# A change to a kernel

A Trainium2 kernel in raw Bass. Each change is traced through the code before it is run; then its result is given, and at the end why.

## The inputs

The reference program's inputs, by name, type and shape:

~~~text
x: float32 [3125, 256]
src: int32 [50000]
dst: int32 [50000]
edge_weight: float32 [50000]
L0_gnn_W_static: float32 [3, 64, 64]
L0_gnn_b_static: float32 [3, 64]
L0_gnn_W1: float32 [256, 128]
L0_gnn_b1: float32 [128]
L0_gnn_W2: float32 [128, 64]
L0_gnn_b2: float32 [64]
L0_gnn_W_aggr: float32 [256, 256]
L0_gnn_b_aggr: float32 [256]
L0_ffn_gate_w: float32 [256, 8]
L0_ffn_gate_b: float32 [8]
L0_ffn_w1: float32 [8, 256, 1024]
L0_ffn_b1: float32 [8, 1024]
L0_ffn_w2: float32 [8, 1024, 256]
L0_ffn_b2: float32 [8, 256]
L1_gnn_W1: float32 [256, 256]
L1_gnn_b1: float32 [256]
L1_gnn_W2: float32 [256, 256]
L1_gnn_b2: float32 [256]
L1_gnn_gamma: float32 [256]
L1_gnn_beta: float32 [256]
L1_ffn_gamma: float32 [256]
L1_ffn_beta: float32 [256]
L1_ffn_Wr: float32 [256, 8]
L1_ffn_br: float32 [8]
L1_ffn_W1: float32 [8, 256, 512]
L1_ffn_b1: float32 [8, 512]
L1_ffn_W2: float32 [8, 512, 256]
L1_ffn_b2: float32 [8, 256]
~~~

## The kernel

This version passes the check below. Parts that the changes do not touch are left out, as marked.

~~~python
from contextlib import ExitStack, contextmanager
import concourse.bass as bass
from concourse import mybir
F32 = mybir.dt.float32
BF16 = mybir.dt.bfloat16
F16 = mybir.dt.float16
I32 = mybir.dt.int32
U32 = mybir.dt.uint32
ALU = mybir.AluOpType
ACT = mybir.ActivationFunctionType
AX = mybir.AxisListType
N, D, E = 3125, 256, 50000
P = 125
T = N // P
NB = T * T
EC = E // P
C0 = 64
# ... lines 18 to 35 left out
    def sem(name):
        sems.append(nc.alloc_semaphore(name=unique(name)))
        return sems[-1]
# ... lines 39 to 44 left out
J = 18
# ... lines 46 to 58 left out
def sort_edges(nc, g):
    ROWS, B = E // P, 4
    Q = ROWS // B
# ... lines 62 to 65 left out
    with stage(nc) as (ctx, sem):
        sb = lambda n, s, d: ctx.enter_context(nc.sbuf_tensor(unique(n), s, d))
        bank = [ctx.enter_context(nc.psum_tensor(unique(f"bank_a{k}"), [128, 512], F32)) for k in range(8)]
        ids_i, w = sb("ids_i", [Q, 2, B * P], I32), sb("w_a", [Q, B * P], F32)
        ids, part = sb("ids", [Q, 2, B * P], F32), sb("part_a", [Q, 2, B * P], F32)
# ... lines 71 to 85 left out
        x, stats, small = g.x_in, sb("stats0", [P, T, 6], F32), sb("small0", [P, 4, T], F32)
        rest = sb("left0", [P, T, C0], F32)
        HID, BOTH, CHUNK = 128, D + C0, 5
# ... lines 89 to 91 left out
        skip, both = sb("skip_a", [P, 2 * CHUNK, D], F32), sb("both_a", [P, 2, T, C0], F32)
# ... lines 93 to 98 left out
        bucket_read, hot_ready, based = sem("bucket_read"), sem("hot_ready_a"), sem("based")
        pair_ready, pair_used = sem("pair_ready"), sem("pair_used")
        placed_ready, placed_sum = sem("placed_ready"), sem("placed_sum")
        rows_done, var_ready, rstd_ready, scale_ready = (sem(k) for k in ("rows_done0", "var_ready0", "rstd_ready0", "scale_ready0"))
        cleared, nn_in = sem("cleared_a"), sem("nn_in")
# ... lines 104 to 106 left out
        normal, part_ready, rest_ready = sem("normal"), sem("part_ready0"), sem("rest_ready0")
# ... lines 108 to 118 left out
        with nc.Block() as block:
            @block.sync
            def _(sp):
# ... lines 122 to 128 left out
                sp.wait_ge(cleared, 1)
                sp.dma_start(low[C0:128, 0:D], g.L0_gnn_W_aggr[C0:128, :]).then_inc(nn_in, 16)
                sp.dma_start(low[0:C0, D:BOTH], g.L0_gnn_W_static[0]).then_inc(nn_in, 16)
                for m in range(T // CHUNK):
                    sp.wait_ge(nn_out_read, (m + 1) * CHUNK)
                    r = m % 2 * CHUNK
                    move(sp, g.skip[:, m * CHUNK:(m + 1) * CHUNK, :], skip[:, r:r + CHUNK, :], skip_out[m % 2])
# ... lines 136 to 140 left out
            def _(pool):
                G = nc.gpsimd
                for out, pattern, base, by_lane in ((limits, [[P, T]], 0, 0), (nth_row, [[1, J]], 0, 0),
                                                    (row_no, [[1, B]], 0, B), (tile_no, [[1, T]], 1, 0)):
                    G.iota(out[:], pattern=pattern, base=base, channel_multiplier=by_lane,
                           allow_small_or_imprecise_dtypes=True).then_inc(consts, 1)
                G.memset(low[:], 0.0).then_inc(cleared, 1)
                G.memset(ones16[:], 1.0).then_inc(ones_set, 1)
                pool.wait_ge(ones_set, 1)
                G.affine_select(out=tri[:], in_=ones16[0:P, 0:P], compare_op=ALU.is_gt, fill=0.0, base=0,
                                pattern=[[1, P]], channel_multiplier=-1).then_inc(consts, 1)
# ... lines 152 to 162 stand in the diff
                A = nc.scalar
                act.dma_start(ids_i[:, 0, :], by_row(g.src)).then_inc(src_in, 16)
                weights = row_field[:].rearrange("q f b e -> q f (b e)")[:, W0:W0 + 3, :]
                act.wait_ge(w_in, 16)
                A.copy(weights[:, 0], w[:]).then_inc(weight_part, 1)
                for k in range(1, 3):
                    act.wait_ge(weight_left, k)
                    A.copy(weights[:, k], left[:]).then_inc(weight_part, 1)
                for n, f in enumerate((SRC, DST, W0, W0 + 1, W0 + 2)):
                    act.wait_ge(selected, n + 3)
                    A.copy(field[:, :, :, f, :], per_tile(f)[:, :, :, None].to_broadcast([P, J, T, 2])).then_inc(field_ready, 1)
                root(nc, act, small[:, 1, :], small[:, 3, :], var_ready, rstd_ready)
                act.wait_ge(scale_ready, 1)
# ... lines 176 to 191 stand in the diff
                    for t in range(t0, t0 + k):
                        act.wait_ge(nn_out, t + 1)
                        if t >= 2 * CHUNK:
                            act.wait_ge(skip_out[t // CHUNK % 2], t // (2 * CHUNK) * 32)
                        A.copy(skip[:, t % (2 * CHUNK), :], bank[7][0:P, 0:D])
                        A.copy(both[:, :, t, :], bank[7][0:P, D:D + 2 * C0].rearrange("p (a c) -> p a c", a=2)
                               ).then_inc(nn_out_read, 1)
                act.wait_ge(pair_used, J)
                for b in range(4, 7):
                    keep_slots(A.copy, b)
            @block.tensor
            def _(pe):
# ... lines 204 to 226 left out
                mm.then_inc(based, 1)
                def turn_two(q):
                    t0, k = TWOS[q]
                    pe.wait_ge(normal, t0 + k)
# ... lines 231 to 254 left out
                def beside(n):
# ... lines 256 to 258 left out
                    elif k == 1:
                        hidden_two(q)
# ... lines 261 to 267 stand in the diff
                for j in range(J):
                    pe.wait_ge(pair_ready, 2 * j + 2)
                    for d in range(T):
                        slot = (j - FROM) * (T // STRETCH) + d // STRETCH
                        while d % STRETCH == 0 and begun < pieces and begun * slots < pieces * (slot + 1):
                            beside(begun)
                            begun += 1
# ... lines 275 to 284 left out
            def _(dve):
# ... lines 286 to 297 left out
                V.tensor_scalar_add(part[:], part[:], ROUND).then_inc(dve_step, 1)
# ... lines 299 to 304 left out
                tiles = row_field[:, SRC_TILE:SRC_TILE + 2].rearrange("q f b e -> q f (b e)")
                V.tensor_scalar(tiles, part[:], -ROUND, 1.0, ALU.add, ALU.add).then_inc(tiles_ready, 1)
                dve.wait_ge(weight_part, 1)
                weights = row_field[:].rearrange("q f b e -> q f (b e)")[:, W0:W0 + 3, :]
                V.tensor_tensor(left[:], w[:], weights[:, 0], ALU.subtract).then_inc(weight_left, 1)
# ... lines 310 to 314 left out
                V.tensor_tensor(left[:], left[:], weights[:, 1], ALU.subtract).then_inc(weight_left, 1)
# ... lines 316 to 327 left out
                for t in range(T):
                    V.bn_stats(stats[:, t, :], x[:, t, :]).then_inc(rows_done, 1)
                dve.wait_ge(rows_done, T)
# ... lines 331 to 337 left out
                V.scalar_tensor_tensor(out=var, in0=var, scalar=1.0 / D, in1=dif, op0=ALU.mult,
                                       op1=ALU.add).then_inc(var_ready, 1)
                dve.wait_ge(hot_ready, J // SIX)
# ... lines 341 to 348 left out
                dve.wait_ge(based, 1)
# ... lines 350 to 375 left out
                for j in range(1, J):
                    rank_of(j)
                    if j >= 2:
# ... lines 379 to 384 stand in the diff
                dve.wait_ge(pair_used, J)
                for b in range(4):
# ... lines 387 to 402 left out
def rank_edges(nc, g):
    G = 16
# ... lines 405 to 407 left out
    with stage(nc) as (ctx, sem):
# ... lines 409 to 414 left out
        ones_nb, before, rest = (scratch([P, P], BF16) for _ in range(3))
        hot, junk = scratch([P, G, 2, HB], BF16), scratch([P, 2, 2, HB], BF16)
        rank = scratch([P, G], F32)
        most, one = scratch([P, 1], F32), scratch([1, 2], F32)
# ... lines 419 to 424 left out
        with nc.Block() as block:
            @block.sync
            def _(sp):
                sp.dma_start(src_i, g.src.rearrange("(p t) -> p t", p=P)).then_inc(edges_in, 16)
                sp.dma_start(dst_i, g.dst.rearrange("(p t) -> p t", p=P)).then_inc(edges_in, 16)
                sp.dma_start(tmp, g.edge_weight.rearrange("(p t) -> p t", p=P)).then_inc(edges_in, 16)
                sp.wait_ge(ranked, 1)
                sp.dma_start(g.edge_rec, rec.rearrange("p t k -> p (t k)")).then_inc(edges_out, 16)
                sp.dma_start(g.edge_key, keyp).then_inc(edges_out, 16)
                sp.dma_start(g.edge_rank, ranks).then_inc(edges_out, 16)
                sp.wait_ge(edges_out, 48)
            @block.gpsimd
            def _(pool):
                pool.iota(iota_nb, pattern=[[HB, 2], [1, HB]], base=0, channel_multiplier=0,
                          allow_small_or_imprecise_dtypes=True).then_inc(consts, 1)
                pool.memset(ones_nb, 1.0).then_inc(ones_set, 1)
                pool.wait_ge(ones_set, 1)
                pool.affine_select(out=before, in_=ones_nb, compare_op=ALU.is_gt, fill=0.0, base=0,
                                   pattern=[[1, P]], channel_multiplier=-1).then_inc(consts, 1)
                pool.affine_select(out=rest, in_=ones_nb, compare_op=ALU.is_ge, fill=0.0, base=0,
                                   pattern=[[-1, P]], channel_multiplier=1).then_inc(consts, 1)
            @block.scalar
            def _(act):
                act.wait_ge(edges_in, 48)
                nc.scalar.copy(rec[:, :, 0], tmp).then_inc(w_placed, 1)
            @block.vector
            def _(dve):
# ... lines 452 to 480 left out
                def keep(i, h, first):
                    dve.wait_ge(rank_read, i * G + W * h + W)
                    V.tensor_copy(ranks[:, bass.ds(i * G + W * h, W)], rank[:, W * h:W * h + W]).then_inc(ranks_kept, 1)
                    dve.wait_ge(ranks_kept, i * (G // W) + h + 1)
# ... lines 485 to 497 left out
                dve.sem_inc(ranked)
# ... lines 499 to 537 left out
            def _(dve):
                nc.vector.memset(zero[:], 0.0).then_inc(zeroed, 1)
                nc.vector.memset(g.room[:], 0.0)
                nc.vector.memset(g.xr[:], 0.0)
                nc.vector.memset(g.deg[:], 0.0)
                nc.vector.memset(g.dyn[:], 0.0)
            @block.sync
            def _(sp):
                sp.wait_ge(zeroed, 1)
                for t in range(T):
                    for c in range(N // NB):
                        at = slice(t * P, (t + 1) * P), slice(c * NB, (c + 1) * NB)
                        sp.dma_start(g.weights[at[0], at[1]], zero[:]).then_inc(stored, 16)
                        sp.dma_start(g.high[at[0], at[1]], zero16[:, 0:NB]).then_inc(stored, 16)
                sp.wait_ge(stored, 2 * 16 * T * (N // NB))
# ... lines 553 to 560 left out
def inverse_root(nc, dve, step, value, rooted, tmp, done):
    dve.wait_ge(done, 1)
    step(nc.vector.reciprocal(tmp, rooted))
    step(nc.vector.tensor_tensor(tmp, tmp, value, ALU.mult))
    step(nc.vector.tensor_tensor(tmp, tmp, rooted, ALU.add))
# ... lines 566 to 579 stand in the diff
    step(V.tensor_tensor(var, stats[:, :, 2], stats[:, :, 5], ALU.add))
    step(V.tensor_scalar_mul(mean, mean, 0.5))
    step(V.tensor_tensor(dif, dif, dif, ALU.mult))
    step(V.tensor_scalar(dif, dif, 0.25, EPS, ALU.mult, ALU.add))
    V.scalar_tensor_tensor(out=var, in0=var, scalar=1.0 / D, in1=dif, op0=ALU.mult, op1=ALU.add).then_inc(var_ready, 1)
    inverse_root(nc, dve, step, var, mean2, dif, rstd_ready)
    with dve.Fori(0, T // FEW) as m:
        for u in range(FEW):
            t = m * FEW + u
            if scale is None:
                V.tensor_scalar(one(xn, t), one(x, t), mean[:, bass.ds(t, 1)], var[:, bass.ds(t, 1)], ALU.subtract,
                                ALU.mult).then_inc(rows_done, 1)
            else:
                V.scalar_tensor_tensor(out=one(xn, t), in0=one(x, t), scalar=mean[:, bass.ds(t, 1)], in1=scale,
                                       op0=ALU.subtract, op1=ALU.mult).then_inc(halfway, 1)
        if scale is not None:
            for u in range(FEW):
                t = m * FEW + u
                dve.wait_ge(halfway, t + 1)
                V.scalar_tensor_tensor(out=one(xn, t), in0=one(xn, t), scalar=var[:, bass.ds(t, 1)], in1=shift,
                                       op0=ALU.mult, op1=ALU.add).then_inc(rows_done, 1)
    dve.wait_ge(rows_done, 2 * T)
# ... lines 602 to 607 left out
def load_slots(nc, g):
    CH = NB // P
    with stage(nc) as (ctx, sem):
        sb = lambda n, s, d: ctx.enter_context(nc.sbuf_tensor(unique(n), s, d))
        raw = sb("raw_slots", [P, CH, P, 2], F32)
        turned = [ctx.enter_context(nc.psum_tensor(unique(f"turned{k}"), [P, 2, 512], F32)) for k in range(2)]
# ... lines 614 to 616 left out
        whole = g.h[:].rearrange("p t c -> p (t c)")[:, 0:NB]
# ... lines 618 to 620 left out
            def _(sp):
                sp.dma_start(raw[:].rearrange("q c e k -> q c (e k)"),
                             g.slots.rearrange("(c q e) k -> q c (e k)", c=CH, q=P)).then_inc(slots_in, 16)
            @block.tensor
            def _(pe):
                pe.wait_ge(slots_in, 16)
                for k in range(2):
                    for c in range(CH):
                        out = turned[k][:, c // 4, (c % 4) * P:(c % 4 + 1) * P]
                        nc.tensor.transpose(out, raw[:, c, :, k], g.ident[0:P, 0:P]).then_inc(turned_done, 1)
            @block.vector
            def _(dve):
                step = Step(dve, dve_step)
                dve.wait_ge(turned_done, 2 * CH)
                for c, (lo, hi) in enumerate(((0, 4 * P), (4 * P, NB))):
                    step(nc.vector.tensor_copy(whole[:, lo:hi], turned[0][:, c, 0:hi - lo]))
                    step(nc.vector.tensor_copy(code[:, lo:hi], turned[1][:, c, 0:hi - lo]))
                step(nc.vector.tensor_scalar(field[:, 0, :], code[:], 7, None, ALU.logical_shift_right))
                step(nc.vector.tensor_scalar(field[:, 1, :], code[:], 127, None, ALU.bitwise_and))
                step(nc.vector.tensor_scalar_add(g.slot_ids[:], field[:], 1.0))
                step(nc.vector.memset(g.slot_deg[:, :, 3:4], 1.0))
                split3(nc, step, whole, lambda k: g.slot_deg[:, :, k], left[:])
def build_blocks(nc, g):
    R = 2
    C = P + 1
    with stage(nc) as (ctx, sem):
        sb = lambda n, s, d: ctx.enter_context(nc.sbuf_tensor(unique(n), s, d))
# ... lines 648 to 657 left out
        hot_ready, weighted = sem("hot_ready_b"), sem("weighted")
# ... lines 659 to 707 left out
            def _(pool):
                def row(s, v, i, first):
                    for j in range(NG):
                        n, r, k = s * NG + j, (v * NG + j) % R, GROUPS[j]
                        if not (first and j < R):
                            pool.wait_ge(blocks, n - R + 1)
                        nc.gpsimd.tensor_copy(degs[:, r, 0:k, :], marks(s, j)[:, 4 * k:12 * k].rearrange(
                            "p (f u z) -> p u f z", f=4, z=2)[:, :, :, 0]).then_inc(degs_ready, 1)
                rows(pool, row)
# ... lines 717 to 734 left out
            def _(sp):
                def row(s, v, i, first):
                    for j in range(NG):
                        n, r, k, lo = s * NG + j, (v * NG + j) % R, GROUPS[j], BASES[j] * P
                        sp.wait_ge(ev_w, n + 1)
                        for p0, p1 in PARTS:
                            sp.dma_start(g.weights[bass.ds(s * P + p0, p1 - p0), lo:lo + k * P],
                                         strip[p0:p1, r, 0:k, :].rearrange("p u e -> p (u e)")).then_inc(strip_out[r], 16)
                rows(sp, row)
                for r in range(R):
                    sp.wait_ge(strip_out[r], (T * NG + 1 - r) // R * 32)
# ... lines 746 to 798 left out
def turn_tiles(nc, pe, rows, width, psum, ident, wait_free, turned, rows_done=None, before=0,
               then=None):
# ... lines 801 to 817 left out
def static_messages(nc, g):
    CHUNK = 5
    with stage(nc) as (ctx, sem):
        sb = lambda n, s, d: ctx.enter_context(nc.sbuf_tensor(unique(n), s, d))
# ... lines 822 to 824 left out
        deg_ready, root_done, dve_step = sem("deg_ready"), sem("root_done_s"), sem("dve_step_s")
        scaled_ready, part_ready, left_ready, own_done = sem("scaled_ready_s"), sem("part_ready_s"), sem("left_ready_s"), sem("own_done")
        NM = T // CHUNK
# ... lines 828 to 830 left out
        with nc.Block() as block:
            @block.sync
            def _(sp):
                move(sp, scaled, g.both[:, 0], product_in)
                sp.dma_start(g.b_static[:], g.L0_gnn_b_static[None, :, :].to_broadcast([P, 3, C0])).then_inc(rest_in, 16)
                sp.dma_start(g.w_static[:], g.L0_gnn_W_static.rearrange("k i o -> i k o")).then_inc(rest_in, 16)
                sp.dma_start(g.b2[:], g.L0_gnn_b2[None, :].to_broadcast([P, C0])).then_inc(rest_in, 16)
                move(sp, g.h, g.both[:, 1], rest_in)
                sp.wait_ge(rest_in, 80)
            @block.scalar
            def _(act):
                root(nc, act, g.dinv_s[:], rooted[:], deg_ready, root_done)
                def part(m, k):
                    if k == 0:
                        act.wait_ge(scaled_ready, m + 1)
                    else:
                        act.wait_ge(left_ready, lefts.index((m, k)) + 1)
                    nc.scalar.copy(g.parts[0][:, at(m), k, :], scaled[:, at(m), :]).then_inc(part_ready, 1)
                for m, k in order:
                    part(m, k)
            @block.vector
            def _(dve):
# ... lines 853 to 857 left out
                def start(m):
                    whole, own, dinv = scaled[:, at(m), :], g.own[:, at(m), :], g.dinv_s[:, at(m), None].to_broadcast(shape)
                    V.tensor_tensor(whole, whole, dinv, ALU.mult).then_inc(scaled_ready, 1)
                    dve.wait_ge(scaled_ready, m + 1)
                    V.tensor_tensor(own, whole, dinv, ALU.mult).then_inc(own_done, 1)
                def subtract(m, k):
                    dve.wait_ge(part_ready, order.index((m, k - 1)) + 1)
                    dve.wait_ge(own_done, m + 1)
                    V.tensor_tensor(scaled[:, at(m), :], scaled[:, at(m), :], g.parts[0][:, at(m), k - 1, :],
                                    ALU.subtract).then_inc(left_ready, 1)
# ... lines 868 to 873 left out
                dve.wait_ge(own_done, NM)
                V.tensor_tensor(g.own[:], g.own[:], g.b_static[:, 0:1, :].to_broadcast([P, T, C0]),
                                ALU.add).then_inc(own_done, 1)
                dve.wait_ge(own_done, NM + 1)
def clear_rows(nc, pool, zero, out, cleared, done):
    nc.gpsimd.memset(zero[:], 0.0).then_inc(cleared, 1)
    pool.wait_ge(cleared, 1)
# ... lines 881 to 888 left out
def static_sums(nc, g, i):
    now, after = g.parts[i % 2], g.parts[(i + 1) % 2]
    with stage(nc) as (ctx, sem):
        sb = lambda n, s, d: ctx.enter_context(nc.sbuf_tensor(unique(n), s, d))
# ... lines 893 to 896 left out
        aggregated, agg_read, before_relu, h_ready = sem("aggregated"), sem("agg_read"), sem("before_relu"), sem("h_ready")
        h_turned, turn_read, multiplied = sem("h_turned_s"), sem("turn_read_s"), sem("multiplied_s")
# ... lines 899 to 904 stand in the diff
            for d in range(T + 3):
                body(d, d % 2)
        within = lambda n: 0 <= n < T
        again = lambda n: n >= 2
# ... lines 909 to 919 stand in the diff
            def _(pe):
# ... lines 921 to 948 left out
            def _(act):
# ... lines 950 to 955 left out
                def take_turned(n, b):
# ... lines 957 to 959 left out
                    nc.scalar.copy(hT[:, b, :], p_turn[b][0:C0, 0:P]).then_inc(turn_read, 1)
# ... lines 961 to 967 left out
            def _(dve):
# ... lines 969 to 981 left out
                def split(n, b):
                    whole, c = scaled[:, b, :], [0]
# ... lines 984 to 988 left out
                    split3(nc, step, whole, lambda k: after[:, n, k, :], left[:])
                    V.scalar_tensor_tensor(out=g.own[:, n, :], in0=whole, scalar=g.dinv_s[:, n:n + 1],
                                           in1=g.b_static[:, i + 1, :], op0=ALU.mult, op1=ALU.add).then_inc(split_step, 1)
                def body(d, b):
                    if within(d):
# ... lines 994 to 1001 stand in the diff
    xr, skip = g.xr, g.room[:, 0:2 * T * D].bitcast(F32).rearrange("p (t c) -> p t c", t=T)
    with stage(nc) as (ctx, sem):
        sb = lambda n, s, d: ctx.enter_context(nc.sbuf_tensor(unique(n), s, d))
        ps = lambda n, k: [ctx.enter_context(nc.psum_tensor(unique(f"{n}{b}"), [128, 512], F32)) for b in range(k)]
        summed, hT = sb("summed_l", [P, 2, 2, C0], F32), sb("hT_l", [C0, 2, P], F32)
        wa, ba = sb("wa_l", [C0, D], F32), sb("ba_l", [P, D], F32)
        p_agg, p_turn, p_out = ps("p_agg_l", 2), ps("p_turn_l", 2), ps("p_out_l", RING)
        aggregated, agg_read, before_relu, h_ready = sem("aggregated_l"), sem("agg_read_l"), sem("before_relu_l"), sem("h_ready_l")
        turned, turn_read, out_done, out_read = sem("turned_l"), sem("turn_read_l"), sem("out_done_l"), sem("out_read_l")
# ... lines 1011 to 1017 stand in the diff
        tiles = lambda k: range(begun(k - 1), begun(k))
        with nc.Block() as block:
            @block.sync
            def _(sp):
                sp.dma_start(wa[:], g.L0_gnn_W_aggr[0:C0, :]).then_inc(wa_in, 16)
                sp.dma_start(ba[:], g.L0_gnn_b_aggr[None, :].to_broadcast([P, D])).then_inc(ba_in, 16)
                sp.wait_ge(aggregated, FIRST)
                for c in range(NM):
                    move(sp, xr[:, part(c), :], g.x.rearrange("(t p) d -> p t d", p=P)[:, part(c), :], x_in[c])
# ... lines 1027 to 1039 stand in the diff
                    pe.wait_ge(h_ready, q + 1)
                    if q >= 2:
                        pe.wait_ge(turn_read, q - 1)
                    nc.tensor.transpose(p_turn[q % 2][0:C0, 0:P], row(g.h, q), g.ident[0:P, 0:P]).then_inc(turned, 1)
                def multiply(q):
                    pe.wait_ge(turn_read, q + 1)
                    if q >= RING:
                        pe.wait_ge(out_read, q - RING + 1)
# ... lines 1048 to 1055 left out
                for k in range(T):
# ... lines 1057 to 1063 left out
                    if k == 0:
                        pe.wait_ge(wa_in, 16)
                    if begun(k) > begun(k - 1):
                        turn_and_multiply(begun(k - 1), begun(k))
                turn_and_multiply(begun(T - 1), T)
            @block.scalar
            def _(act):
                for q in range(T):
                    act.wait_ge(turned, q + 1)
                    if q >= 2:
                        act.wait_ge(out_done, q - 1)
                    nc.scalar.copy(hT[:, q % 2, :], p_turn[q % 2][0:C0, 0:P]).then_inc(turn_read, 1)
            @block.vector
            def _(dve):
                V = nc.vector
                def update(k, b):
# ... lines 1080 to 1083 left out
                    V.scalar_tensor_tensor(out=summed[:, b, 1, :], in0=summed[:, b, 0, :], scalar=g.dinv_s[:, k:k + 1],
                                           in1=row(g.own, k), op0=ALU.mult, op1=ALU.add).then_inc(before_relu, 1)
# ... lines 1086 to 1091 stand in the diff
                    V.tensor_tensor(xr[:, part(c), :], xr[:, part(c), :], skip[:, part(c), :], ALU.add).then_inc(based, 1)
                def add(q):
                    dve.wait_ge(based, q // FEW + 1)
# ... lines 1095 to 1114 stand in the diff
        rec, keyp, rank = sb("rec_x", [P, EC, 2], F32), sb("keyp_x", [P, EC], F32), sb("rank_x", [P, EC], F32)
        low, at = sb("low_x", [P, EC], F32), sb("at_x", [P, EC], U32)
# ... lines 1117 to 1120 left out
        with nc.Block() as block:
            @block.sync
            def _(sp):
                sp.dma_start(rec[:].rearrange("p t k -> p (t k)"), g.edge_rec).then_inc(edges_in, 16)
                sp.dma_start(keyp[:], g.edge_key).then_inc(edges_in, 16)
                sp.dma_start(rank[:], g.edge_rank).then_inc(edges_in, 16)
                sp.wait_ge(blanked, 2)
                sp.dma_start(g.slots.rearrange("(p n) k -> p (n k)", p=P),
                             blank[:].rearrange("p n k -> p (n k)")).then_inc(blank_out, 16)
# ... lines 1130 to 1152 left out
            def _(pool):
                bound = pool.to_reg(NB * P - 1)
                pool.wait_ge(blank_out, 16)
                with pool.Fori(0, EC // 4) as i:
                    pool.wait_ge(four_ready, i + 1)
                    pool.sem_inc(go)
# ... lines 1159 to 1166 left out
        sb = lambda n, s, d: ctx.enter_context(nc.sbuf_tensor(unique(n), s, d))
# ... lines 1168 to 1240 left out
            def _(pe):
                def body(s, d, n, counts, begin):
                    pe.wait_ge(hot, n + 1)
                    nc.tensor.matmul(p_w[:, 0:P], src32[:], dst32[:], start=True, stop=True)
                    nc.tensor.matmul(p_c[:, 0:P], src16[:], dst16[:], start=True, stop=True)
                    nc.tensor.matmul(p_t[:, 0:P], dst16[:], src16[:], start=True, stop=True)
                    nc.tensor.matmul(p_deg[:, 0:4], dst16[:], degs[:], start=True, stop=True).then_inc(product, 1)
                    pe.wait_ge(turned_ready, n + 1)
                    nc.tensor.matmul(p_dyn[:, 0:3 * C0], turned[:], xrow[:], start=True, stop=True).then_inc(dyn_done, 1)
                buckets(pe, body)
# ... lines 1251 to 1262 left out
def add_high_counts(nc, g, i):
    rounds = nc.values_load(g.rounds[0:1, 0:1], min_val=1, max_val=2)
    with nc.If(rounds > 1):
        nc.all_engine_barrier()
        with stage(nc) as (ctx, sem):
            high = ctx.enter_context(nc.sbuf_tensor(unique("high_y"), [P, P], BF16))
            part = ctx.enter_context(nc.sbuf_tensor(unique("part_y"), [P, 3 * C0], BF16))
# ... lines 1270 to 1276 left out
            with nc.Block() as block:
                @block.sync
                def _(sp):
                    def body(s, d, n):
                        sp.dma_start(high[:], g.high[bass.ds(s * P, P), bass.ds(d * P, P)]).then_inc(read, 16)
                        sp.wait_ge(used, n + 1)
                        sp.sem_inc(held)
                    blocks(sp, body)
                @block.tensor
                def _(pe):
                    def body(s, d, n):
                        pe.wait_ge(read, (n + 1) * 16)
                        pe.wait_ge(taken, n + 1)
                        nc.tensor.matmul(total[:, 0:3 * C0], high[:], part[:], start=True, stop=True).then_inc(summed, 1)
                    blocks(pe, body)
                @block.vector
                def _(dve):
                    V = nc.vector
                    def body(s, d, n):
# ... lines 1296 to 1306 left out
                        dve.sem_inc(used)
# ... lines 1308 to 1315 left out
def route_first(nc, g, ahead_in):
    with stage(nc) as (ctx, sem):
        sb = lambda n, s, d: ctx.enter_context(nc.sbuf_tensor(unique(n), s, d))
        ps = lambda n: ctx.enter_context(nc.psum_tensor(unique(n), [128, 512], F32))
        xn, xT = sb("xn_r", [P, T, D], F32), sb("xT_r", [128, F, N], F32)
        C, PARTS_OF = P + 1, 5
        lane, tile = sb("lane_r", [P, T, 2], BF16), sb("tile_r", [P, T, 2], BF16)
        lane_hot, tile_hot = sb("lane_hot_r", [P, T, C], BF16), sb("tile_hot_r", [P, PARTS_OF, T, SLOTS], BF16)
        which, number16 = sb("which_r", [P, T, 2], BF16), sb("number16_r", [P, SLOTS], BF16)
# ... lines 1325 to 1331 stand in the diff
        logits, a, b = sb("logits_r", [P, T, NE], F32), sb("a_r", [P, T, NE], F32), sb("b_r", [P, T, NE], F32)
        hot, totals = sb("hot_r", [P, T, NE], F32), sb("totals_r", [P, 2, T, NE], F32)
# ... lines 1334 to 1339 left out
        rows_done, var_ready, root_done = sem("rows_done_r"), sem("var_ready_r"), sem("root_done_r")
# ... lines 1341 to 1344 left out
        with nc.Block() as block:
            @block.sync
            def _(sp):
# ... lines 1348 to 1355 left out
                for m in range(T // 5):
                    now = slice(m * 5, (m + 1) * 5)
                    sp.wait_ge(rows_done, T + 5 * (m + 1))
# ... lines 1359 to 1375 left out
            def _(act):
                root(nc, act, small[:, 1, :], small[:, 3, :], var_ready, root_done)
                def take_gate(q):
                    t0, k = QUADS[q]
                    act.wait_ge(gate_done, q + 1)
                    nc.scalar.copy(by_gate[:, t0 * P:(t0 + k) * P], p_by_gate[0:NE, 0:k * P]).then_inc(gate_read, 1)
                n = 0
                for q, (t0, k) in enumerate(QUADS):
                    for f in range(F):
                        act.wait_ge(turned, n + 1)
                        nc.scalar.copy(xT[:, f, t0 * P:(t0 + k) * P], psum[n % 4][:, 0:k * P]).then_inc(turn_read, 1)
# ... lines 1387 to 1393 left out
            def _(pe):
# ... lines 1395 to 1413 left out
                turn_tiles(nc, pe, xn, D, psum, g.ident, turn_read, turned, rows_done, T, gate_quad)
# ... lines 1415 to 1424 left out
                mm.then_inc(listed, 1)
            @block.vector
# ... lines 1427 to 1433 stand in the diff
                V = nc.vector
                step(V.tensor_tensor(logits[:], p_gate[0:P, 0:T * NE].rearrange("p (t e) -> p t e", e=NE),
                                     gate_b[:, None, :].to_broadcast([P, T, NE]), ALU.add))
                step(V.tensor_reduce(top[:], logits[:], AX.X, ALU.max))
                V.tensor_tensor(a[:], logits[:], bc(top), ALU.subtract).then_inc(exp_asked, 1)
# ... lines 1439 to 1442 left out
                dve.sem_inc(hot_ready)
# ... lines 1444 to 1448 left out
                step(V.tensor_tensor(left[:], total[:], shares[:, 0, :, 0], ALU.subtract))
# ... lines 1450 to 1498 left out
def first_experts(nc, g, ahead_in):
    M1 = F1 // 128
    with stage(nc) as (ctx, sem):
        sb = lambda n, s, d: ctx.enter_context(nc.sbuf_tensor(unique(n), s, d))
# ... lines 1503 to 1505 left out
        w1, w2, b2, b1_rows = g.w1_first, g.w2_first, g.b2_first, g.b1_rows1
# ... lines 1507 to 1519 left out
        out_done, out_read = sem("out_done_f"), sem("out_read_f")
# ... lines 1521 to 1523 left out
            def _(sp):
                for e in range(2, NE):
                    k = e % 2
                    sp.wait_ge(hid_done, (e - 1) * M1)
                    sp.dma_start(w1[:, k], g.L0_ffn_w1[e].rearrange("(f i) o -> i f o", i=128)).then_inc(w_in[k], 16)
                    sp.wait_ge(out_done, (e - 1) * CT)
                    sp.dma_start(w2[:, k], g.L0_ffn_w2[e].rearrange("(m i) o -> i m o", i=128)).then_inc(w_in[k], 16)
# ... lines 1531 to 1652 left out
def second_gnn(nc, g):
    RING = 5
    FEW = 5
    BATCHES = [(0, 5), (5, T)]
    CHUNKS = [(t, min(4, T - t)) for t in range(0, T, 4)]
# ... lines 1658 to 1660 left out
    with stage(nc) as (ctx, sem):
        sb = lambda n, s, d: ctx.enter_context(nc.sbuf_tensor(unique(n), s, d))
        xn, later = sb("xn_w", [P, T, D], F32), sb("later_w", [P, T, D], F32)
# ... lines 1664 to 1670 left out
        stats, small = sb("stats_w", [P, T, 6], F32), sb("small_w", [P, 6, T], F32)
# ... lines 1672 to 1681 left out
        dve_step, x_added, rows_done = sem("dve_step_w"), sem("x_added_w"), sem("rows_done_w")
        deg_ready, deg_rooted, var_ready, root_done = (sem(k) for k in ("deg_ready", "deg_rooted", "var_ready_w", "root_done_w"))
# ... lines 1684 to 1698 left out
        whole = lambda c: slice(CHUNKS[c][0] * P, (CHUNKS[c][0] + CHUNKS[c][1]) * P)
        wide = lambda c: CHUNKS[c][1] * P
        with nc.Block() as block:
# ... lines 1702 to 1714 left out
            def _(pool):
                for o, (i, chunks) in enumerate(ORDER):
                    for s in range(T):
                        if within(chunks, s):
                            n = nth(o, s)
                            own = strips[:, n % RING, (s - chunks[0][0]) * P:(s - chunks[0][0] + 1) * P]
                            pool.wait_ge(strip_in[n % RING], turn(n))
                            nc.gpsimd.tensor_tensor(own, own, g.ident[0:P, 0:P], ALU.add).then_inc(looped, 1)
            @block.scalar
            def _(act):
                A = nc.scalar
# ... lines 1726 to 1845 left out
            def _(dve):
# ... lines 1847 to 1856 left out
                for n, (lo, hi) in enumerate(BATCHES):
# ... lines 1858 to 1865 left out
                    mean, var, dif, mean2, base, both = (small[:, k, lo:hi] for k in range(6))
# ... lines 1867 to 1965 left out
def route_second(nc, g, w_all_in):
    with stage(nc) as (ctx, sem):
        sb = lambda n, s, d: ctx.enter_context(nc.sbuf_tensor(unique(n), s, d))
        ps = lambda n: ctx.enter_context(nc.psum_tensor(unique(n), [128, 512], F32))
        xn, xT = sb("xn_z", [P, T, D], F32), sb("xT_z", [128, F, N], F32)
# ... lines 1971 to 1978 left out
        part, rest = sb("part_z", [P, 2, T], F32), sb("rest_z", [P, 2, T], F32)
        stats, small = sb("stats_z", [P, T, 6], F32), sb("small_z", [P, 4, T], F32)
# ... lines 1981 to 1989 left out
        tiles, ends, starts = (sb(f"{k}_z", [P, NE], F32) for k in ("tiles", "ends", "starts"))
# ... lines 1991 to 1994 left out
        rows_done, var_ready, root_done = sem("rows_done_z"), sem("var_ready_z"), sem("root_done_z")
# ... lines 1996 to 1998 left out
        xn_out, halfway = sem("xn_out_z"), sem("halfway")
# ... lines 2000 to 2166 left out
        sb = lambda n, s, d: ctx.enter_context(nc.sbuf_tensor(unique(n), s, d))
# ... lines 2168 to 2181 left out
            def _(sp):
                sp.dma_start(b1_rows[:], g.L1_ffn_b1.rearrange("e (m i) -> (e m) i", i=128)).then_inc(b1_in, 16)
# ... lines 2184 to 2306 left out
def combine_second(nc, g):
    FEW = 5
    with stage(nc) as (ctx, sem):
        y = ctx.enter_context(nc.sbuf_tensor(unique("y_u"), [P, 2, T, D], F32))
        loaded = [sem(f"loaded_u{m}") for m in range(T // FEW)]
        first_added, summed, x_out = sem("first_added"), sem("summed_u"), sem("x_out_u")
        by_tile = lambda a: a.rearrange("(t p) d -> p t d", p=P)
        with nc.Block() as block:
            @block.sync
            def _(sp):
                for m in range(T // FEW):
                    now = slice(m * FEW, (m + 1) * FEW)
                    for k in range(2):
                        move(sp, y[:, k, now, :], by_tile(g.results2[k * N:(k + 1) * N, :])[:, now, :], loaded[m])
            @block.vector
            def _(dve):
                for t in range(T):
                    dve.wait_ge(loaded[t // FEW], 64)
                    for k in range(2):
                        if k:
                            dve.wait_ge(first_added, t + 1)
                        nc.vector.scalar_tensor_tensor(
                            out=g.xr[:, t, :], in0=y[:, k, t, :], scalar=g.shares[:, k, t:t + 1], in1=g.xr[:, t, :],
                            op0=ALU.mult, op1=ALU.add).then_inc(summed if k else first_added, 1)
            @block.scalar
            def _(act):
                for m in range(T // FEW):
                    now = slice(m * FEW, (m + 1) * FEW)
                    act.wait_ge(summed, (m + 1) * FEW)
                    move(act, by_tile(g.out)[:, now, :], g.xr[:, now, :], x_out)
                act.wait_ge(x_out, T // FEW * 32)
def second_ffn(nc, g):
    with ExitStack() as ctx:
        sb = lambda n, s, d: ctx.enter_context(nc.sbuf_tensor(unique(n), s, d))
# ... lines 2341 to 2348 left out
            def _(pe):
                pe.wait_ge(w_all_in, NE * 32)
# ... lines 2351 to 2359 left out
            def _(pool):
                pool.iota(g.iota[:], pattern=[[1, 128]], base=1, channel_multiplier=0,
                          allow_small_or_imprecise_dtypes=True).then_inc(ready, 1)
                pool.memset(g.ones[:], 1.0).then_inc(ones_ready, 1)
                pool.wait_ge(ones_ready, 1)
                pool.affine_select(out=g.ident[:], in_=g.ones[:], compare_op=ALU.is_equal, fill=0.0, base=0,
                                   pattern=[[-1, 128]], channel_multiplier=1).then_inc(ready, 1)
                pool.wait_ge(ready, 2)
def program(nc, g):
    dram = lambda n, s: nc.dram_tensor(n, s, F32).ap()
    g.slots = dram("slots", (NB * P, 2))
    g.xn, g.weights, g.dinv = dram("xn_dram", (N, D)), dram("weights_dram", (N, N)), dram("dinv_dram", (N,))
    g.edge_rec, g.edge_key, g.edge_rank = dram("edge_rec", (P, 2 * EC)), dram("edge_key", (P, EC)), dram("edge_rank", (P, EC))
    g.high = nc.dram_tensor("high_counts", (N, N), BF16).ap()
    g.skip, g.both = dram("skip_dram", (P, T, D)), dram("both_dram", (P, 2, T, C0))
    g.results = dram("results_dram", (N, D))
    g.results2 = dram("results2_dram", (2 * N, D))
    with ExitStack() as whole:
        keep = lambda ctx, n, s, d: ctx.enter_context(nc.sbuf_tensor(unique(n), s, d))
        g.spare = keep(whole, "spare", [128, 4], F32)
        g.ident, g.ones = keep(whole, "ident", [128, 128], F32), keep(whole, "ones", [128, 128], F32)
        g.iota = keep(whole, "iota", [128, 128], BF16)
        g.rounds, g.all_rounds = keep(whole, "rounds", [1, 1], I32), keep(whole, "all_rounds", [1, 1], I32)
# ... lines 2383 to 2388 stand in the diff
            with ExitStack() as build:
                g.marks = keep(build, "marks", [P, NB * FOLD], BF16)
                scratch = Scratch(g.marks)
                g.slot_ids, g.slot_deg = scratch([P, 2, NB], F32), scratch([P, NB, 4], BF16)
                with ExitStack() as ctx:
                    g.x_in = keep(ctx, "x_in", [P, T, D], F32)
                    sort_edges(nc, g)
                g.xr = whole.enter_context(nc.sbuf_tensor(unique("xr"), [P, T, D], F32, side="right"))
                g.room = graph.enter_context(nc.sbuf_tensor(unique("counts"), [P, (T - FIRST) * N + 3], BF16, side="right"))
                g.first_counts = g.xr[:].rearrange("p t c -> p (t c)").bitcast(BF16)[:, 0:FIRST * N].rearrange(
# ... lines 2399 to 2402 left out
            g.parts, g.own = (g.xparts, keep(graph, "parts", [P, T, 3, C0], BF16)), keep(graph, "own", [P, T, C0], F32)
            g.w_static, g.b_static = keep(graph, "w_static", [C0, 3, C0], F32), keep(graph, "b_static", [P, 3, C0], F32)
            g.dinv_s, g.b2 = keep(graph, "dinv_s", [P, T], F32), keep(graph, "b2", [P, C0], F32)
# ... lines 2406 to 2445 left out
~~~

## The check

Each version is built for the chip and then run in the instruction-level simulator with its race detector on. The run must end, and the outputs must be finite and agree with the reference within bounds. A version can fail by a data race, a semaphore race, a deadlock, NaN or inf, wrong values, a read of memory that it has not written, or a refusal by the build. The simulator fills memory that was never written with NaN and refuses most reads of bytes that still belong to an earlier tile.

## Change 1, to the kernel above

~~~diff
--- before.py
+++ after.py
@@ -152,11 +152,6 @@
                 marks = g.marks[:].rearrange("p (s m) -> p s m", s=T)
                 for b, k in enumerate(GROUPS):
                     G.memset(marks[:, :, BASES[b] * FOLD + 2 * FIELDS * k:(BASES[b] + k) * FOLD], 1.0).then_inc(ones_marked, 1)
-                pool.wait_ge(part_ready, 1)
-                G.tensor_tensor(rest[:], x[:, :, 0:C0], g.xparts[:, :, 0, :], ALU.subtract).then_inc(rest_ready, 1)
-                pool.wait_ge(part_ready, 2)
-                pool.wait_ge(rest_ready, 1)
-                G.tensor_tensor(rest[:], rest[:], g.xparts[:, :, 1, :], ALU.subtract).then_inc(rest_ready, 1)
                 pool.wait_ge(ones_marked, NG)
             @block.scalar
             def _(act):
@@ -176,16 +171,16 @@
                 for t in range(T):
                     A.activation(x[:, t, :], x[:, t, :], ACT.Identity, bias=small[:, 1, t:t + 1],
                                  scale=small[:, 3, t:t + 1]).then_inc(normal, 1)
-                act.wait_ge(normal, T)
-                A.copy(g.xparts[:, :, 0, :], x[:, :, 0:C0]).then_inc(part_ready, 1)
                 act.wait_ge(nn_in, 96)
                 for q, (t0, k) in enumerate(TWOS):
                     act.wait_ge(nn_turned, q + 1)
                     A.copy(xT[:, q % 2, 0:k].rearrange("i u f e -> i (u f e)"),
                            bank[7][:, 0:k * F * P]).then_inc(nn_turn_read, 1)
-                    if q in (2, 4):
-                        act.wait_ge(rest_ready, q // 2)
-                        A.copy(g.xparts[:, :, q // 2, :], rest[:]).then_inc(part_ready, 1)
+                    if q == 1:
+                        A.copy(g.xparts[:, :, 0, :], x[:, :, 0:C0]).then_inc(part_ready, 1)
+                    if q in (4, 7):
+                        act.wait_ge(rest_ready, q // 3)
+                        A.copy(g.xparts[:, :, q // 3, :], rest[:]).then_inc(part_ready, 1)
                     act.wait_ge(nn_hid, q + 1)
                     A.activation(hid[:, q % 2, 0:k].rearrange("i u e -> i (u e)"), bank[7][:, D:D + k * P], ACT.Gelu,
                                  bias=b1[:, 0:1]).then_inc(nn_gelu, 1)
@@ -261,7 +256,7 @@
                     else:
                         out_one(q, k - 2)
                 STRETCH = 5
-                FROM, TILL = 3, J - 1
+                FROM, TILL = 2, J
                 slots, pieces = (TILL - FROM) * T // STRETCH, 2 * len(TWOS) + T
                 pe.wait_ge(nn_in, 96)
                 begun = 0
@@ -379,6 +374,13 @@
                         dve.wait_ge(pair_used, j - 1)
                     value_of(j)
                     place_of(j)
+                    if j == 6:
+                        dve.wait_ge(part_ready, 1)
+                        V.tensor_tensor(rest[:], x[:, :, 0:C0], g.xparts[:, :, 0, :], ALU.subtract).then_inc(rest_ready, 1)
+                    if j == 10:
+                        dve.wait_ge(part_ready, 2)
+                        dve.wait_ge(rest_ready, 1)
+                        V.tensor_tensor(rest[:], rest[:], g.xparts[:, :, 1, :], ALU.subtract).then_inc(rest_ready, 1)
                 step(V.scalar_tensor_tensor(out=counts[:], in0=rank[:], scalar=float(CAPACITY), in1=valid[:],
                                             op0=ALU.is_lt, op1=ALU.mult))
                 V.tensor_reduce(placed[:], counts[:], AX.XY, ALU.add).then_inc(placed_ready, 1)
@@ -566,14 +568,17 @@
     step(nc.vector.tensor_scalar_mul(tmp, tmp, 0.5))
     step(nc.vector.reciprocal(value, tmp))
 def layer_norm(nc, dve, step, x, xn, stats, small, rows_done, var_ready, rstd_ready, scale=None, shift=None,
-               halfway=None):
+               halfway=None, measured=False):
     V = nc.vector
     one = lambda a, t: a[:, bass.ds(t, 1), :].rearrange("p a k -> p (a k)")
     FEW = 5
-    with dve.Fori(0, T // FEW) as m:
-        for u in range(FEW):
-            V.bn_stats(one(stats, m * FEW + u), one(x, m * FEW + u)).then_inc(rows_done, 1)
-    dve.wait_ge(rows_done, T)
+    if measured:
+        dve.sem_inc(rows_done, T)
+    else:
+        with dve.Fori(0, T // FEW) as m:
+            for u in range(FEW):
+                V.bn_stats(one(stats, m * FEW + u), one(x, m * FEW + u)).then_inc(rows_done, 1)
+        dve.wait_ge(rows_done, T)
     mean, var, dif, mean2 = (small[:, k, :] for k in range(4))
     step(V.tensor_tensor(mean, stats[:, :, 1], stats[:, :, 4], ALU.add))
     step(V.tensor_tensor(dif, stats[:, :, 1], stats[:, :, 4], ALU.subtract))
@@ -899,6 +904,7 @@
         scaled_ready, split_step = sem("scaled_ready"), sem("split_step")
         zero = sb("zero_s", [P, 5 * D], F32) if i == 1 else None
         cleared, clear_out = sem("cleared_s"), sem("clear_out_s")
+        weighted = sem("weighted_s")
         SPLIT = 6
         row = lambda a, t: a[:, bass.ds(t, 1), :].rearrange("p a c -> p (a c)")
         def over_tiles(body):
@@ -909,11 +915,6 @@
         with nc.Block() as block:
             @block.gpsimd
             def _(pool):
-                if i == 0:
-                    nc.gpsimd.tensor_tensor(g.h[:], g.h[:], g.b2[:, None, :].to_broadcast([P, T, C0]), ALU.add).then_inc(cleared, 1)
-                    pool.wait_ge(cleared, 1)
-                    nc.gpsimd.tensor_tensor(g.dyn[:], g.dyn[:], g.h[:], ALU.mult).then_inc(cleared, 1)
-                    pool.wait_ge(cleared, 2)
                 if i == 1:
                     clear_rows(nc, pool, zero, g.results.rearrange("n d -> (n d)"), cleared, clear_out)
             @block.tensor
@@ -994,8 +995,14 @@
                         update(d, b)
                     if within(d - 3):
                         split(d - 3, 1 - b)
+                if i == 0:
+                    V.tensor_tensor(g.h[:], g.h[:], g.b2[:, None, :].to_broadcast([P, T, C0]), ALU.add).then_inc(weighted, 1)
+                    dve.wait_ge(weighted, 1)
+                    V.tensor_tensor(g.dyn[:], g.dyn[:], g.h[:], ALU.mult).then_inc(weighted, 1)
                 over_tiles(body)
                 dve.wait_ge(h_ready, T)
+                if i == 0:
+                    dve.wait_ge(weighted, 2)
 def last_sums(nc, g):
     RING, FROM = 4, 16
     now = g.parts[0]
@@ -1011,7 +1018,7 @@
         FEW = 5
         NM = T // FEW
         x_in, skip_in = [sem(f"x_in_l{m}") for m in range(NM)], [sem(f"skip_in_l{m}") for m in range(NM)]
-        wa_in, ba_in, skipped, based = sem("wa_in_l"), sem("ba_in_l"), sem("skipped_l"), sem("based_l")
+        wa_in, ba_in, skipped, based, measured = (sem(k) for k in ("wa_in_l", "ba_in_l", "skipped_l", "based_l", "measured_l"))
         row = lambda a, t: a[:, t, :]
         part = lambda c: slice(FEW * c, FEW * (c + 1))
         begun = lambda k: 0 if k < FROM else min(3 * (k - FROM + 1), k - 1)
@@ -1027,13 +1034,6 @@
                 sp.wait_ge(aggregated, FIRST + 5)
                 for c in range(NM):
                     move(sp, skip[:, part(c), :], g.skip[:, part(c), :], skip_in[c])
-            @block.gpsimd
-            def _(pool):
-                pool.wait_ge(ba_in, 16)
-                for c in range(NM):
-                    pool.wait_ge(skip_in[c], 32)
-                    nc.gpsimd.tensor_tensor(skip[:, part(c), :], skip[:, part(c), :],
-                                            ba[:, None, :].to_broadcast([P, FEW, D]), ALU.add).then_inc(skipped, 1)
             @block.tensor
             def _(pe):
                 def turn(q):
@@ -1086,6 +1086,10 @@
                     dve.wait_ge(before_relu, k + 1)
                     V.scalar_tensor_tensor(out=row(g.h, k), in0=summed[:, b, 1, :], scalar=0.0, in1=row(g.dyn, k),
                                            op0=ALU.max, op1=ALU.add).then_inc(h_ready, 1)
+                def share(c):
+                    dve.wait_ge(skip_in[c], 32)
+                    V.tensor_tensor(skip[:, part(c), :], skip[:, part(c), :], ba[:, None, :].to_broadcast([P, FEW, D]),
+                                    ALU.add).then_inc(skipped, 1)
                 def base(c):
                     dve.wait_ge(x_in[c], 32)
                     dve.wait_ge(skipped, c + 1)
@@ -1095,20 +1099,27 @@
                     dve.wait_ge(out_done, q + 1)
                     V.tensor_tensor(xr[:, q, :], xr[:, q, :], p_out[q % RING][0:P, 0:D],
                                     ALU.add).then_inc(out_read, 1)
+                def measure(q):
+                    dve.wait_ge(out_read, q + 1)
+                    V.bn_stats(g.stats[:, q, :], xr[:, q, :]).then_inc(measured, 1)
+                dve.wait_ge(ba_in, 16)
                 bases = 0
                 for k in range(T):
                     update(k, k % 2)
-                    for q in tiles(k):
-                        while bases * FEW <= q:
-                            base(bases)
-                            bases += 1
+                    if k >= FROM - 2 and (k - FROM) % 2 == 0 and bases < NM:
+                        share(bases)
+                    elif k >= FROM - 1 and bases < NM:
+                        base(bases)
+                        bases += 1
+                    for q in tiles(k - 1):
                         add(q)
-                while bases < NM:
-                    base(bases)
-                    bases += 1
-                for q in range(begun(T - 1), T):
+                        if q > 0:
+                            measure(q - 1)
+                for q in range(begun(T - 2), T):
                     add(q)
-                dve.wait_ge(out_read, T)
+                    measure(q - 1)
+                measure(T - 1)
+                dve.wait_ge(measured, T)
 def scatter_again(nc, g):
     with stage(nc) as (ctx, sem):
         sb = lambda n, s, d: ctx.enter_context(nc.sbuf_tensor(unique(n), s, d))
@@ -1325,7 +1336,7 @@
         shares, left = sb("shares_r", [P, 3, T, 2], BF16), sb("left_r", [P, T], F32)
         row_no, free, token = sb("row_no_r", [P, 1], F32), sb("free_r", [P, SLOTS], F32), sb("token_r", [P, SLOTS], F32)
         part, rest = sb("part_r", [P, T], F32), sb("rest_r", [P, T], F32)
-        stats, small = sb("stats_r", [P, T, 6], F32), sb("small_r", [P, 4, T], F32)
+        stats, small = g.stats, sb("small_r", [P, 4, T], F32)
         gate, gate_b = sb("gate_r", [128, F, NE], F32), sb("gate_b_r", [P, NE], F32)
         tri = sb("tri_r", [P, P], F32)
         number, rev = sb("number_r", [P, NE], F32), sb("rev_r", [P, NE], F32)
@@ -1427,7 +1438,7 @@
             def _(dve):
                 step = Step(dve, dve_step)
                 bc = lambda v: v[:, :, None].to_broadcast([P, T, NE])
-                layer_norm(nc, dve, step, g.xr, xn, stats, small, rows_done, var_ready, root_done)
+                layer_norm(nc, dve, step, g.xr, xn, stats, small, rows_done, var_ready, root_done, measured=True)
                 dve.wait_ge(gated, len(QUADS))
                 dve.wait_ge(w_in, 32)
                 dve.wait_ge(consts, 6)
@@ -2383,6 +2394,7 @@
         g.offset = keep(whole, "offset", [P, 1], F32)
         g.deg = keep(whole, "deg", [P, T, 4], F32)
         prepare(nc, g)
+        g.stats = keep(whole, "stats", [P, T, 6], F32)
         g.dyn, g.h = keep(whole, "dyn", [P, T, C0], F32), keep(whole, "h", [P, T, C0], F32)
         with ExitStack() as graph:
             g.xparts = keep(graph, "xparts", [P, T, 3, C0], BF16)
~~~

### Trace

1. The diff, in order.
 - `sort_edges`, Pool: both `rest` subtractions go, with waits on `part_ready` and `rest_ready`.
 - `sort_edges`, ACT: `wait_ge(normal, T)` goes; the copy to `g.xparts[.., 0, ..]` moves to q == 1, the other two to q in (4, 7).
 - `sort_edges`, PE: `FROM, TILL` 3, J-1 become 2, J.
 - `sort_edges`, DVE: the subtractions appear at j == 6 and j == 10.
 - `layer_norm`: `measured` replaces the `bn_stats` loop by `dve.sem_inc(rows_done, T)`.
 - `static_sums`: the `g.h`, `g.dyn` work moves from Pool to DVE, with semaphore `weighted`.
 - `last_sums`: Pool block gone; `share`, `measure`, a new schedule, semaphore `measured`.
 - `route_first`: `stats` becomes `g.stats`; `program` allocates it, [125, 25, 6] F32.

2. ACT copy at q == 1. It reads all 25 tiles of `x`, written by `A.activation(...).then_inc(normal, 1)` on the same engine. Does anything still prove tiles 4 to 24 complete? `nn_turned` 2 proves `normal` 4. But ACT passed `act.wait_ge(nn_hid, 1)` in trip q = 0. The hidden product for q = 0 consumes `xT`, written by the ACT copy that increments `nn_turn_read`, and this copy follows all 25 activations. The Trainium skill's PSUM page gives ScalarE a strict FIFO queue, so that copy's completion follows theirs. The PE wait on `nn_turn_read` is in left-out lines, but the product could not be right without it. The removed wait is covered by that chain.

3. Handshake on `rest`. DVE j = 6: waits `part_ready` 1, reads `x` and part 0, writes `rest`, `rest_ready` 1. ACT q = 4: `wait_ge(rest_ready, 4 // 3 = 1)`, writes part 1, `part_ready` 2. DVE j = 10: waits `part_ready` 2 (ACT has finished reading `rest`) and `rest_ready` 1 (its own write landed), writes, `rest_ready` 2. ACT q = 7: `7 // 3 = 2`, writes part 2. Every pair is ordered, and each semaphore has one incrementing engine. Operands are SBUF tensors starting at partition 0, legal on DVE.

4. Can these waits close a cycle with PE? T = 25, 13 entries in TWOS, pieces = 26 + 25 = 51, slots = 16*25//5 = 80. For j < 2 the slot is -10 to -1, so `0 < 51*(slot+1)` is false. The last slot is 79, so begun reaches 51. Pieces for q start at 4q.
 - q = 1 turn is piece 4: 320 < 51*(slot+1) at slot 6, j = 3. DVE waits for it only at j = 6, after `place_of(6)`, so PE has its pairs through j = 6.
 - q = 4 turn is piece 16: 1280 < 51*26 = 1326 at slot 25, j = 7. DVE waits at j = 10, after pair 10 was prepared.
 - ACT at q = 7 needs `rest_ready` 2. That turn is piece 28: 2240 < 51*44 = 2244, slot 43, j = 10. PE may later stall on gelu of q = 7 around slot 47, j = 11. DVE's j = 10 needs only `pair_used` 9 and `part_ready` 2, so it releases ACT.
 No cycle.

5. Does an earlier start at j = 2 need something from later DVE trips? ACT's normal loop needs `scale_ready`, whose increment is in left-out lines. DVE stalls on `pair_used` for j = 2 only in trip j = 4, so only an increment inside a late trip could hurt. The printed lines inside the j loop have none. The last nn pieces now fall in j = 17; ACT still reads all of them before its `pair_used` J wait, and each bank 7 turn is gated by the same handshakes.

6. `static_sums`, i == 0. DVE adds `g.b2` to `g.h`, waits `weighted` 1, multiplies `g.dyn`, and waits 2 at the end. `g.h` and `g.b2` came by DMA with `sp.wait_ge(rest_in, 80)` in an earlier stage. Could the sums touch `g.h` or `g.dyn` meanwhile? The Pool version ran beside `over_tiles` without a wait from any other engine, and it is now earlier in the very queue that does the updates. The Pool body is empty for i == 0, which is valid Python; i == 1 still uses `cleared`.

7. `last_sums` schedule. NM = 5. `share(bases)` runs at k = 14, 16, 18, 20, 22; `base` at k = 15, 17, 19, 21, 23; at k = 24 bases = 5 and both branches fail. `begun`: 16→3, 17→6, 18→9, 19→12, 20→15, 21→18, 22→21, 23→22, 24→23.
 Adds come from `tiles(k - 1)`: k = 17: 0-2; 18: 3-5; 19: 6-8; 20: 9-11; 21: 12-14; 22: 15-17; 23: 18-20; 24: 21; the tail from begun(23) = 22: 22-24. All 25 once.
 Is a base ever missing? q = 5 at k = 18 needs `based` 2, given at 17; q = 10 at k = 20 needs 3, given at 19; q = 15 at k = 22 needs 4, given at 21; q = 20 at k = 23 needs 5, given earlier in that same trip. Program order satisfies each.

8. PE against the delayed adds. RING = 4, so multiply(q) waits `out_read` q-3. At PE k = 17, q = 5 needs 2, and DVE k = 17 adds 0-2 after `update(17)`, whose sum precedes these multiplies. At k = 22, q = 20 needs 17; DVE k = 22 reaches 18. At k = 24, q = 22 needs 19; DVE k = 23 reached 21. Tail q = 24 needs 21, also reached, and 22 comes at k = 24. Turning q = 20 at k = 22 needs `h_ready` 21, from `update(20)`. In general PE k needs at most begun(k)-4, DVE k provides begun(k-1), at least begun(k)-3. No deadlock.

9. Memory in `last_sums`. `share(c)` waits `skip_in[c]` 32 (two DMAs, as before) and `ba_in` 16 is waited for once up front. The skip DMA waits `aggregated` FIRST + 5; 5 tiles of 3125 bf16 are 15625 elements, and skip needs 12800, so it overwrites only consumed counts. `base` waits `skipped` c+1, covering the same-engine read-after-write. `measure(q)` waits `out_read` q+1, so `bn_stats` sees the finished row. Calls: add(1) → measure(0), ..., add(24) → measure(23), then measure(24); `measured` reaches 25 and is waited for.

10. `g.stats` into `route_first`. All 25 rows are written before the stage ends, and the old code measured the same `g.xr`. `rows_done` receives T at once, then 25 normalisations; `sp` waits T + 5(m+1), and DVE waits 2T = 50. Can an early `sem_inc` release a reader of `xn`? The PE and sync waits need counts above T, met only by normalising instructions. The sequencer handles `sem_inc` before it issues those, and no instruction precedes it on this semaphore, so the order of increments is fixed. Does an increment of 25 build? The Trainium skill states steps of 1 for compute semaphores; whether a bare sequencer increment takes a larger value, it does not say. This stays a small refusal risk.

11. Space: `g.stats` is 600 bytes, held beyond its old stage. The total cannot be formed from the printed lines. It is allocated after `prepare`, before every reader.

12. Weighing. The riskiest new access is ACT's read of all of `x` at q == 1 without `wait_ge(normal, T)`; `act.wait_ge(nn_hid, q + 1)` in trip 0 closes it through `nn_turn_read`. The schedule counts in both rewritten loops agree. What remains is `sem_inc(rows_done, T)` and 600 bytes of space. The forecast is a pass.

Verdict before the run: it passes the check (chance of passing: 80 in 100).

### Result

The version passed the check. It also gave the right result on a Trainium2 chip.

## Why change 1 passed

A near version deadlocked:

~~~text
DeadlockException: Deadlock detected!
simulate(): machine quiescent with 5 timeline(s) still parked — deadlock:
  Core 0: DVE waits for an instruction of its own.
  The program has branches, so an instruction said to be still to come may never run.
  Core 0: DVE is stuck at I-10504 (EventSemaphore, just before kernel.py:1100): based_l_1 (Sem121) is 4 and must be >= 5. DVE I-10516 (TensorTensor, kernel.py:1096) would add 1, but comes 7 instructions after this wait, on the same engine.
[cut]
~~~

From that version to this one:

~~~diff
--- before.py
+++ after.py
@@ -1107,7 +1107,7 @@
                 for k in range(T):
                     update(k, k % 2)
-                    if k >= FROM - 1 and (k - FROM + 1) % 2 == 0 and bases < NM:
+                    if k >= FROM - 2 and (k - FROM) % 2 == 0 and bases < NM:
                         share(bases)
-                    elif k >= FROM and bases < NM:
+                    elif k >= FROM - 1 and bases < NM:
                         base(bases)
                         bases += 1
~~~

The place with no slack is the DVE loop of `last_sums`. `add(q)` waits `based` for `q // FEW + 1`, and only `base(c)`, on the same engine, increments it. A missing base can therefore never arrive later.

With FROM = 16, `share` runs at k = 14, 16, 18, 20, 22. `elif k >= FROM - 1` puts `base` at k = 15, 17, 19, 21, 23. The adds of trip 23 are `tiles(22)`, q = 18 to 20. q = 20 needs `based` 5, which `base(4)` gives earlier in that same trip.

The near version shared at k = 15, 17, 19, 21, 23 and based at k = 16, 18, 20, 22, 24. At k = 23 it issued `share(4)` and then `add(20)`, with only four bases done. The message says exactly this: `based_l_1` "is 4 and must be >= 5", and the DVE instruction that would add 1 "comes 7 instructions after this wait, on the same engine".

Moving both conditions one trip earlier cures it. The deciding rule comes from the code and the message: on one engine, an increment must precede in program order the wait it satisfies. The version passed the simulator check and, as a separate run, gave the right result on a Trainium2 chip.

The trace in hindsight. The forecast was right. Step 7 decided it: it listed the `share` and `base` trips and found q = 20 at k = 23 needing `based` 5, "given earlier in that same trip". Step 12 named the ACT read of `x` as riskiest, while the near version broke at the place step 7 had checked.

Steps 2 and 4 rested on left-out lines for the PE wait on `nn_turn_read`, the entries of TWOS and the order inside `beside`; step 5 rested on the unprinted increment of `scale_ready`.

The result settles two doubts: `dve.sem_inc(rows_done, T)` builds and runs, and the extra 600 bytes of `g.stats` fit.

To carry over. When a loop is rescheduled so that one engine both increments a semaphore and waits on it, list the trip of each increment and of each wait, and check the last, tightest pair: here `base(4)` and `add(20)`, both in trip 23.
